# A change to a kernel

A Trainium2 kernel in Tile for eight cores. Each change is traced through the code before it is run; then its result is given, and at the end why.

## The inputs

From the reference program:

~~~python
kernel_name = 'mk_sandwich_d1_jaxref_r8_bacea6'
~~~

The reference program's inputs, by name, type and shape, before any split over the cores:

~~~text
L0_attn_states: bfloat16 [4, 1024, 128]
L0_attn_Wq: bfloat16 [128, 1024]
L0_attn_bq: bfloat16 [1024]
L0_attn_Wk: bfloat16 [128, 1024]
L0_attn_bk: bfloat16 [1024]
L0_attn_Wv: bfloat16 [128, 1024]
L0_attn_bv: bfloat16 [1024]
L0_attn_Wo: bfloat16 [1024, 128]
L0_attn_bo: bfloat16 [128]
L0_ffn_q_w: bfloat16 [128, 128]
L0_ffn_q_b: bfloat16 [128]
L0_ffn_k_w: bfloat16 [128, 64]
L0_ffn_k_b: bfloat16 [64]
L0_ffn_v_w: bfloat16 [128, 64]
L0_ffn_v_b: bfloat16 [64]
L0_ffn_o_w: bfloat16 [128, 128]
L0_ffn_o_b: bfloat16 [128]
L0_ffn_router_w: bfloat16 [128, 8]
L0_ffn_router_b: bfloat16 [8]
L0_ffn_w1: bfloat16 [8, 128, 256]
L0_ffn_b1: bfloat16 [8, 256]
L0_ffn_w2: bfloat16 [8, 256, 128]
L0_ffn_b2: bfloat16 [8, 128]
~~~

## The kernel

This version passes the check below.

~~~python
import concourse.bass as bass
import concourse.tile as tile
from concourse import mybir
from concourse.libnrt import ArmIdentity
from concourse.kernels.custom_comms.operand import get_peer_info
BF = mybir.dt.bfloat16
FP = mybir.dt.float32
U32 = mybir.dt.uint32
AF = mybir.ActivationFunctionType
ALU = mybir.AluOpType
POOL = mybir.EngineType.Pool
SP = mybir.EngineType.SP
ORDERED = {mybir.EngineType.PE, mybir.EngineType.Activation, mybir.EngineType.DVE, POOL}
NE = 8
SHIFT = 1.0 / 16
EPS = 1e-5
SAFE = (1e-20, 1e20)
PARTS = [(0, 4), (4, 2), (6, 2)]
LN_JOBS = 3
def input_shard_spec():
    batch = ("core_a", "core_b")
    return {
        "L0_attn_states": (batch, None, None),
        "L0_attn_Wq": (None, "hbm"),
        "L0_attn_Wk": (None, "hbm"),
        "L0_attn_Wv": (None, "hbm"),
        "L0_attn_bq": ("hbm",),
        "L0_attn_bk": ("hbm",),
        "L0_attn_bv": ("hbm",),
        "L0_attn_Wo": ("hbm", None),
    }
class Named:
    def __init__(self, pool, kernel):
        self.pool, self.kernel = pool, kernel
    def tile(self, shape, dtype, name, **kw):
        return self.pool.tile(shape, dtype, name=name + self.kernel.suffix, **kw)
class Kernel:
    def __init__(self, tc, ins, outs):
        self.tc, self.nc, self.ins, self.out = tc, tc.nc, ins, outs[0]
    def step(self, produce, act):
        if produce is not None:
            produce()
        act()
        self.run_due(self.n)
        self.n += 1
    def later(self, delay, fn):
        self.seq += 1
        self.due.append((self.n + delay, self.seq, fn))
    def run_due(self, upto):
        while True:
            ready = sorted(d for d in self.due if d[0] <= upto)
            if not ready:
                return
            self.due.remove(ready[0])
            ready[0][2]()
    def flush(self):
        while self.due:
            self.run_due(self.n)
            self.n += 1
    def once(self, shape, dtype, name):
        if name not in self.made:
            self.made[name] = self.const.tile(shape, dtype, name=name)
        return self.made[name]
    def ps_s(self, name, shape=(128, 2, 512), dtype=FP):
        return self.ps.tile(list(shape), dtype, name=name, tag="s", bufs=2)
    def ps_w(self, name, shape, dtype=FP):
        return self.ps.tile(list(shape), dtype, name=name, tag="w", bufs=4)
    def ln_stats(self, src, n, name):
        nc, wk = self.nc, self.work
        st = wk.tile([128, n, 6], FP, name=f"st_{name}", tag=f"st{n}")
        mv = wk.tile([128, n, 2], FP, name=f"mv_{name}", tag=f"mv{n}")
        rs = wk.tile([128, n], FP, name=f"rs_{name}", tag=f"rs{n}")
        for t in range(n):
            nc.vector.bn_stats(st[:, t, :], src(t))
        for t in range(n):
            nc.vector.bn_aggr(mv[:, t, :], st[:, t, :])
        nc.vector.tensor_scalar(rs[:], mv[:, :, 1], EPS, None, op0=ALU.add)
        nc.gpsimd.tensor_tensor(rs[:], rs[:], self.neg_half[:, 0:n], op=ALU.pow)
        return mv, rs
    def ln_apply(self, dst, src, mv, rs, n):
        for t in range(n):
            self.nc.vector.tensor_scalar(dst(t), src(t), mv[:, t, 0:1], rs[:, t : t + 1], op0=ALU.subtract, op1=ALU.mult)
    def ln_add(self, dst, src, add, mv, rs, n, name):
        nc = self.nc
        cen = self.work.tile([128, n, 128], FP, name=f"cen_{name}", tag=f"cen{n}")
        for t in range(n):
            nc.vector.tensor_scalar(cen[:, t, :], src(t), mv[:, t, 0:1], None, op0=ALU.subtract)
        def scale():
            for t in range(n):
                nc.vector.scalar_tensor_tensor(dst(t), cen[:, t, :], rs[:, t : t + 1], add(t), op0=ALU.mult, op1=ALU.add)
        return scale
    def g(self, n):
        return self.ins["L0_" + n].ap()
    def zero(self, t, eng):
        flat = t[:]
        if len(flat.shape) == 3:
            flat = flat.rearrange("p a b -> p (a b)")
        elif len(flat.shape) == 4:
            flat = flat.rearrange("p a b c -> p (a b c)")
        eng.memset(flat.bitcast(FP), 0.0)
    def load_first(self):
        nc, c, g = self.nc, self.const, self.g
        self.x = [c.tile([128, 4, 128], BF, name=f"x{h}") for h in range(2)]
        xs = g("attn_states")[0, :, :].rearrange("(j p) d -> p j d", p=128)
        raw = [c.tile([128, 512], BF, name=f"raw_w{i}") for i in range(3)]
        self.w = [c.tile([128, 512], BF, name=f"w_{i}") for i in range(3)]
        b = [c.tile([1, 512], BF, name=f"raw_b{i}") for i in range(3)]
        names = ("q", "k", "v")
        nc.sync.dma_start(out=self.x[0][:], in_=xs[:, 0:4, :])
        nc.scalar.dma_start(out=raw[0][:], in_=g("attn_Wq"))
        nc.scalar.dma_start(out=raw[1][:], in_=g("attn_Wk"))
        nc.gpsimd.dma_start(out=raw[2][:], in_=g("attn_Wv"))
        for i, n in enumerate(names):
            nc.sync.dma_start(out=b[i][:], in_=g("attn_b" + n).unsqueeze(0))
        nc.sync.dma_start(out=self.x[1][:], in_=xs[:, 4:8, :])
        self.center = c.tile([128, 128], BF, name="center")
        nc.gpsimd.memset(self.center[:], -1.0 / 128)
        nc.gpsimd.affine_select(out=self.center[:], in_=self.center[:], pattern=[[1, 128]], compare_op=ALU.not_equal,
                                fill=127.0 / 128, base=0, channel_multiplier=-1)
        self.neg_half = c.tile([128, 8], FP, name="neg_half")
        nc.gpsimd.memset(self.neg_half[:], -0.5)
        self.ident = c.tile([128, 128], BF, name="ident")
        nc.gpsimd.memset(self.ident[:], 1.0)
        nc.gpsimd.affine_select(out=self.ident[:], in_=self.ident[:], pattern=[[1, 128]], compare_op=ALU.is_equal,
                                fill=0.0, base=0, channel_multiplier=-1)
        self.frac = c.tile([1, 128], BF, name="frac")
        nc.vector.memset(self.frac[:], 1.0 / (128 * SHIFT))
        self.zeros = c.tile([128, 512], BF, name="zeros")
        self.zero(self.zeros, nc.vector)
        s = self.ps_s("warm")
        for _ in range(7):
            nc.tensor.matmul(s[:, 0, :], lhsT=self.zeros[:, 0:128], rhs=self.zeros[:], start=True, stop=True)
        self.vt = [c.tile([128, 4, 8, 65], BF, name=f"vt{h}") for h in range(2)]
        for h in range(2):
            nc.gpsimd.memset(self.vt[h][:, :, :, 64:65], 1.0)
        self.raw, self.b = raw, b
    def fold_biases(self):
        s = self.ps_s("fold_qk")
        for i in range(2):
            self.fold(i, s[:, i, :], lambda dst, src: self.nc.scalar.activation(dst, src, AF.Copy))
    def fold(self, i, ps, copy):
        nc = self.nc
        nc.tensor.matmul(ps, lhsT=self.center[:], rhs=self.raw[i][:], start=True, stop=False)
        nc.tensor.matmul(ps, lhsT=self.frac[:], rhs=self.b[i][:], start=False, stop=True)
        copy(self.w[i][:], ps)
    def keep_warm(self, n):
        ps = self.ps_w("warm2", [128, 512])
        for _ in range(n):
            self.nc.tensor.matmul(ps[:], lhsT=self.zeros[:, 0:128], rhs=self.zeros[:], start=True, stop=True)
    def load_rest(self):
        nc, c, g = self.nc, self.const, self.g
        self.wo = c.tile([128, 4, 128], BF, name="wo")
        nc.sync.dma_start(out=self.wo[:], in_=g("attn_Wo").rearrange("(c p) d -> p c d", p=128))
        self.bo = c.tile([128, 128], BF, name="bo")
        nc.sync.dma_start(out=self.bo[:], in_=g("attn_bo").unsqueeze(0).to_broadcast([128, 128]))
    def load_second(self):
        nc, c, g = self.nc, self.const, self.g
        pool, dma = nc.gpsimd, nc.sync.dma_start
        bias = {n: c.tile([128, 128], BF, name=n + "b") for n in "kqv"}
        self.kbpad, self.qbpad, self.vb = bias["k"], bias["q"], bias["v"][:, 0:64]
        self.q2w = c.tile([128, 128], BF, name="q2w")
        self.v2w = c.tile([128, 64], BF, name="v2w")
        self.kpad = c.tile([128, 128], BF, name="kpad")
        self.qpad = c.tile([128, 128], BF, name="qpad")
        self.o2w = c.tile([128, 128], BF, name="o2w")
        self.raw_rw = c.tile([128, NE], BF, name="rw")
        self.raw_w1 = c.tile([128, NE, 256], BF, name="w1")
        self.w2 = c.tile([128, NE, 2, 128], BF, name="w2")
        self.b2 = c.tile([128, 128], BF, name="b2")
        self.v2 = c.tile([128, 8, 16, 5], BF, name="v2")
        self.ones = c.tile([128, 512], BF, name="ones")
        self.hmask = hmask = c.tile([128, 16], FP, name="hmask")
        self.iota = c.tile([128, NE], FP, name="iota")
        self.aoT = [c.tile([128, 64 * nt], BF, name=f"aoT{k}") for k, (_, nt) in enumerate(PARTS)]
        self.combT = [c.tile([128, 64 * nt], BF, name=f"combT{k}") for k, (_, nt) in enumerate(PARTS)]
        dma(out=self.q2w[:], in_=g("ffn_q_w"))
        dma(out=self.kpad[:, 0:64], in_=g("ffn_k_w"))
        dma(out=self.v2w[:], in_=g("ffn_v_w"))
        dma(out=self.raw_rw[:], in_=g("ffn_router_w"))
        dma(out=self.raw_w1[:], in_=g("ffn_w1").rearrange("e d f -> d e f"))
        dma(out=self.w2[:], in_=g("ffn_w2").rearrange("e (c p) d -> p e c d", p=128))
        def biases():
            for t in bias.values():
                self.zero(t, pool)
            dma(out=self.kbpad[0:1, 0:64], in_=g("ffn_k_b").unsqueeze(0))
            dma(out=self.qbpad[0:1, 0:64].rearrange("p (n d) -> p n d", d=4),
                in_=g("ffn_q_b").unsqueeze(0).rearrange("p (n d) -> p n d", d=8)[:, :, 0:4])
            dma(out=self.vb[0:1, :], in_=g("ffn_v_b").unsqueeze(0))
        def pads():
            pool.memset(self.kpad[:, 64:128], 0.0)
            pool.memset(self.qpad[:, 64:128], 0.0)
            pool.tensor_copy(self.qpad[:, 0:64].rearrange("p (n d) -> p n d", d=4),
                             self.q2w[:].rearrange("p (n d) -> p n d", d=8)[:, :, 0:4])
        def output():
            self.zero(self.o2w, pool)
            dma(out=self.o2w[0:64, :], in_=g("ffn_o_w")[0:64, :])
            dma(out=self.o2w[65:66, :], in_=g("ffn_o_b").unsqueeze(0))
            self.zero(self.b2, pool)
            dma(out=self.b2[0:NE, :], in_=g("ffn_b2"))
        def mask():
            pool.memset(hmask[:], 1.0)
            pool.affine_select(out=hmask[:], in_=hmask[:], pattern=[[-4, 16]], compare_op=ALU.is_ge, fill=0.0, base=0,
                               channel_multiplier=1)
            pool.affine_select(out=hmask[:], in_=hmask[:], pattern=[[4, 16]], compare_op=ALU.is_ge, fill=0.0, base=3,
                               channel_multiplier=-1)
        def iota():
            for e in range(NE):
                pool.memset(self.iota[:, e : e + 1], float(e))
        work = [biases, output, mask, iota, lambda: pool.memset(self.ones[:], 1.0),
                lambda: pool.memset(self.v2[:, :, :, 4:5], 1.0), pads]
        for a, t in zip(self.aoT, self.combT):
            work.append(lambda a=a, t=t: (pool.memset(a[64:128, :], 1.0), self.zero(t, pool)))
        for k, f in enumerate(work):
            self.later(k, f)
        def columns():
            self.bcol = c.tile([128, 2], FP, name="bcol")
            ps = self.ps_w("bcol_ps", [128, 2])
            for i, b in enumerate((self.kbpad, self.qbpad)):
                nc.tensor.matmul(ps[:, i : i + 1], lhsT=b[:], rhs=self.ones[:, 0:1], start=True, stop=True)
            nc.vector.tensor_copy(self.bcol[:], ps[:])
        self.later(len(work) + 4, columns)
    def compose(self):
        nc, c, g = self.nc, self.const, self.g
        oT = c.tile([128, 128], BF, name="oT")
        self.w1 = c.tile([128, NE, 256], BF, name="w1f")
        self.rw = c.tile([128, NE], BF, name="rwf")
        flat = lambda t: t[:].rearrange("p e f -> p (e f)")
        def first():
            pt = self.ps_w("oT_ps", [128, 128], BF)
            nc.tensor.transpose(pt[:], self.o2w[:], self.ident[:])
            nc.vector.tensor_copy(oT[:], pt[:])
            self.later(2, router)
        def router():
            ps = self.ps_w("rwf_ps", [128, NE])
            nc.tensor.matmul(ps[:], lhsT=oT[:], rhs=self.raw_rw[:], start=True, stop=True)
            nc.vector.tensor_copy(self.rw[:], ps[:])
            nc.sync.dma_start(out=self.rw[64:65, :], in_=g("ffn_router_b").unsqueeze(0))
            for k in range(4):
                self.later(1 + k, lambda k=k: experts(k))
        def experts(k):
            cols = slice(512 * k, 512 * k + 512)
            ps = self.ps_w(f"w1f_ps{k}", [128, 512])
            nc.tensor.matmul(ps[:], lhsT=oT[:], rhs=flat(self.raw_w1)[:, cols], start=True, stop=True)
            nc.vector.tensor_copy(flat(self.w1)[:, cols], ps[:])
            if k == 3:
                nc.sync.dma_start(out=self.w1[64:65, :, :], in_=g("ffn_b1").unsqueeze(0))
        self.later(1, first)
    def norm_x(self, h):
        nc = self.nc
        xn = self.work.tile([128, 4, 128], BF, name=f"xn{h}", tag="xn")
        self.xnT[h] = self.const.tile([128, 512], BF, name=f"xnT{h}")
        x = self.x[h]
        pairs = [self.ln_stats(lambda t, a=a: x[:, a + t, :], 2, f"x{h}{a}") for a in (0, 2)]
        def apply(i):
            a = 2 * i
            self.ln_apply(lambda t: xn[:, a + t, :], lambda t: x[:, a + t, :], *pairs[i], 2)
        def transposes(i):
            pt = self.ps_w(f"xnT_ps{h}{i}", [128, 2, 128], BF)
            for t in range(2):
                nc.tensor.transpose(pt[:, t, :], xn[:, 2 * i + t, :], self.ident[:])
            nc.vector.tensor_scalar(self.xnT[h][:, 256 * i : 256 * i + 256], pt[:].rearrange("p t d -> p (t d)"), SHIFT, None,
                                    op0=ALU.add)
        return apply, transposes
    def proj_qk(self, p, h):
        nc = self.nc
        s = self.ps_s(f"qk_ps{p}{h}")
        cs = slice(128 * p, 128 * p + 128)
        def produce():
            for i in range(2):
                nc.tensor.matmul(s[:, i, :], lhsT=self.w[i][:, cs], rhs=self.xnT[h][:], start=True, stop=True)
        def act():
            t = self.const.tile([128, 2, 512], BF, name=f"qk{p}{h}")
            nc.scalar.activation(t[:], s[:], AF.Tanh)
            self.qk[p][h] = t
        self.step(produce, act)
    def proj_v(self, h, u):
        nc = self.nc
        s = self.ps_s(f"v_ps{h}{u}")
        def produce():
            for i in range(2):
                t = 2 * u + i
                nc.tensor.matmul(s[:, i, :], lhsT=self.xnT[h][:, 128 * t : 128 * t + 128], rhs=self.w[2][:], start=True, stop=True)
        def act():
            nc.scalar.activation(self.vt[h][:, 2 * u : 2 * u + 2, :, 0:64],
                                 s[:].rearrange("p t (n d) -> p t n d", n=8), AF.Tanh)
        self.step(produce, act)
    def attn1(self, p, c):
        nc = self.nc
        t0, nt = PARTS[c]
        w = 128 * nt
        h, qoff = t0 // 4, 128 * (t0 % 4)
        if nt == 4:
            jobs = [[(t0, 0)], [(t0 + 2, 2)], [(t0 + 1, 1), (t0 + 3, 3)]]
        else:
            jobs = [[(t0, 0), (t0 + 1, 1)]]
        per = 512 // w
        jobs = [[(kt, 0) for kt in range(k, k + per)] for k in range(0, t0, per)] + jobs
        if nt == 4:
            banks = [self.ps_w(f"acc{p}{c}{i}", [128, nt, 65]) for i in range(2)]
            acc = [b[:] for b in banks]
        else:
            banks = [self.ps_w(f"acc{p}{c}", [128, 2, nt, 65])]
            acc = [banks[0][:, i, :, :] for i in range(2)]
        peak = self.causal_peaks(p, c) if self.safe else None
        def init():
            for b in banks:
                flat = b[:].rearrange("p q d -> p (q d)") if nt == 4 else b[:].rearrange("p i q d -> p (i q d)")
                nc.tensor.matmul(flat, lhsT=self.zeros[:, 0:128], rhs=self.zeros[:, 0:260], start=True, stop=False,
                                 skip_group_check=True)
        def pv(job, pr, first, last):
            if first:
                init()
            elif c:
                nc.tensor.matmul(banks[0][:].rearrange("p i q d -> p (i q d)"), lhsT=self.zeros[:, 0:128],
                                 rhs=self.zeros[:, 0:260], start=False, stop=False, skip_group_check=True)
            off = 0
            for kt, q0 in job:
                for qt in range(q0, nt):
                    for i in range(2):
                        c0 = off + 128 * (qt - q0)
                        nc.tensor.matmul(acc[i][:, qt, :], lhsT=pr[:, i, c0 : c0 + 128],
                                         rhs=self.vt[kt // 4][:, kt % 4, 2 * p + i, :],
                                         start=False, stop=last and qt == nt - 1, skip_group_check=True)
                off += w - 128 * q0
            if last:
                normalize()
        def normalize():
            ctx = self.work.tile([128, nt, 2, 64], BF, name=f"ctx{p}{c}", tag=f"ctx{nt}")
            for i in range(2):
                r = self.r1[:, 2 * p + i, t0 : t0 + nt]
                nc.vector.reciprocal(r, acc[i][:, :, 64])
                nc.vector.tensor_tensor(ctx[:, :, i, :], acc[i][:, :, 0:64],
                                        r.unsqueeze(2).to_broadcast([128, nt, 64]), op=ALU.mult)
            def transposes():
                pt = self.ps_w(f"ctxT_ps{p}{c}", [128, nt, 128], BF)
                for qt in range(nt):
                    nc.tensor.transpose(pt[:, qt, :], ctx[:, qt, :, :].rearrange("p i d -> p (i d)"), self.ident[:])
                self.ctxT[p][c] = self.once([128, nt, 128], BF, f"ctxT{p}{c}")
                nc.vector.tensor_copy(self.ctxT[p][c][:], pt[:])
                if p == 3:
                    self.later(1, lambda: self.wo_send(c))
            self.later(2, transposes)
        for n, job in enumerate(jobs):
            s = self.ps_s(f"s{p}{c}{n}")
            pr = self.probs.tile([128, 2, 512], BF, name=f"p{p}{c}{n}", tag="p")
            tot = sum(w - 128 * q0 for _, q0 in job)
            diag = job[0][0] >= t0
            def produce(job=job, s=s):
                off = 0
                for kt, q0 in job:
                    for i in range(2):
                        r = slice(64 * i, 64 * i + 64)
                        nc.tensor.matmul(s[:, i, off : off + w - 128 * q0],
                                         lhsT=self.qk[p][kt // 4][r, 1, 128 * (kt % 4) : 128 * (kt % 4) + 128],
                                         rhs=self.qk[p][h][r, 0, qoff + 128 * q0 : qoff + w], start=True, stop=not self.safe)
                        if self.safe:
                            nc.tensor.matmul(s[:, i, off : off + w - 128 * q0], lhsT=self.minus[:],
                                             rhs=peak[:, i, 128 * q0 : w], start=False, stop=True)
                    off += w - 128 * q0
            def act(job=job, s=s, pr=pr, tot=tot, diag=diag):
                nc.scalar.activation(pr[:, :, 0:tot], s[:, :, 0:tot], AF.Exp, scale=0.125)
                if not diag:
                    return
                if len(job) == 2:
                    b = (w - 128 * job[0][1]) // 128
                    blocks = pr[:].rearrange("p i (b c) -> p i b c", c=128)[:, :, 0 : b + 1 : b, :]
                    pat = [[0, 2], [0, 2], [1, 128]]
                else:
                    blocks, pat = pr[:, :, 0:128], [[0, 2], [1, 128]]
                nc.gpsimd.affine_select(out=blocks, in_=blocks, pattern=pat, compare_op=ALU.is_ge, fill=0.0, base=0,
                                        channel_multiplier=-1)
            self.later(3 if diag else 2, lambda job=job, pr=pr, n=n: pv(job, pr, n == 0, n == len(jobs) - 1))
            self.step(produce, act)
    def wo_send(self, c):
        nc = self.nc
        nt = PARTS[c][1]
        y = self.ps_w(f"y{c}", [128, nt, 128])
        def project(qt):
            for p in range(4):
                nc.tensor.matmul(y[:, qt, :], lhsT=self.ctxT[p][c][:, qt, :], rhs=self.wo[:, p, :], start=p == 0, stop=p == 3)
        for qt in range(nt):
            self.later(qt, lambda qt=qt: project(qt))
        self.later(nt - 1, lambda: self.send(c, y))
    def send(self, c, y):
        nc, tc, cc = self.nc, self.tc, self.cc
        nt = PARTS[c][1]
        self.ysb[c] = self.once([128, nt, 128], BF, f"ysb{c}")
        nc.vector.scalar_tensor_tensor(self.ysb[c][:], self.bo[:].unsqueeze(1).to_broadcast([128, nt, 128]), 0.5, y[:],
                                       op0=ALU.mult, op1=ALU.add)
        for arm in tc.SwitchCoreId([POOL], n=128):
            to = peer_of(arm, arm.logical % 8 ^ 1)
            cc.remote_dma(self.yr[c][:], self.ysb[c][:], remote_sem=cc.sems[self.sem0 + c], pid=to.peer_pid,
                          routing_id=to.peer_routing_id, dma_engine_mask=to.peer_dma_mask)
    def receive(self, c):
        cc = self.cc
        for arm in self.tc.SwitchCoreId([POOL], n=128):
            n = bin(from_mask(arm, arm.logical % 8 ^ 1)).count("1")
            cc.wait_inc(cc.sems[self.sem0 + c], n, acquire=[self.yr[c][:]])
        nt = PARTS[c][1]
        self.ys[c] = self.work.tile([128, nt, 128], FP, name=f"ys{c}", tag="ys")
        self.nc.vector.tensor_tensor(self.ys[c][:], self.ysb[c][:], self.yr[c][:], op=ALU.add)
    def causal_peaks(self, p, c):
        nc, wk = self.nc, self.work
        t0, nt = PARTS[c]
        d = wk.tile([128, 2, 128 * nt], BF, name=f"pk{p}{c}", tag="pk")
        for i in range(2):
            r = slice(64 * i, 64 * i + 64)
            for qt in range(nt):
                tq = t0 + qt
                n = 128 * (tq + 1)
                s = self.ps_s(f"m{p}{c}{i}{qt}")
                for h in range((n + 511) // 512):
                    m = min(512, n - 512 * h)
                    nc.tensor.matmul(s[:, h, 0:m], lhsT=self.qk[p][tq // 4][r, 0, 128 * (tq % 4) : 128 * (tq % 4) + 128],
                                     rhs=self.qk[p][h][r, 1, 0:m], start=True, stop=True)
                row = wk.tile([128, 1024], FP, name=f"row{p}{c}{i}{qt}", tag="row")
                nc.vector.tensor_copy(row[:, 0:n], s[:].rearrange("p h k -> p (h k)")[:, 0:n])
                nc.gpsimd.affine_select(out=row[:, 0:n], in_=row[:, 0:n], pattern=[[-1, n]], compare_op=ALU.is_ge, fill=-3e38,
                                        base=128 * tq, channel_multiplier=1)
                self.diagonal(d[:, i, 128 * qt : 128 * qt + 128], row[:, 0:n], f"{p}{c}{i}{qt}")
        return d
    def peaks(self, c, n):
        nc, wk = self.nc, self.work
        no = PARTS[c][1] // 2
        d = wk.tile([128, 2, 128 * no], BF, name=f"pq{c}{n}", tag="pk")
        for i in range(2):
            for qt in range(no):
                s = self.ps_s(f"n{c}{n}{i}{qt}")
                for h in range(2):
                    nc.tensor.matmul(s[:, h, :], lhsT=self.q2T[c][:, n + i, 128 * qt : 128 * qt + 128],
                                     rhs=self.k2T[:, 512 * h : 512 * h + 512], start=True, stop=True)
                self.diagonal(d[:, i, 128 * qt : 128 * qt + 128], s[:].rearrange("p h k -> p (h k)"), f"q{c}{n}{i}{qt}")
        return d
    def diagonal(self, out, rows, name):
        nc = self.nc
        m = self.work.tile([128, 1], FP, name=f"mx{name}", tag="mx")
        nc.vector.tensor_reduce(m[:], rows, axis=mybir.AxisListType.X, op=ALU.max)
        nc.vector.tensor_scalar(out, self.ident[:], m[:], None, op0=ALU.mult)
    def check(self):
        nc, wk = self.nc, self.work
        ge = wk.tile([128, 128], FP, name="ge", tag="ge", bufs=1)
        nc.vector.tensor_scalar(ge[:], self.r[:], SAFE[0], None, op0=ALU.is_ge)
        nc.vector.scalar_tensor_tensor(ge[:], self.r[:], SAFE[1], ge[:], op0=ALU.is_le, op1=ALU.mult)
        nc.vector.tensor_reduce(self.ok[:], ge[:], axis=mybir.AxisListType.X, op=ALU.min)
        self.cc.remote_dma_broadcast_einops(self.oks[:], self.ok[:], remote_sem=self.cc.sems[12], repeat="R p f -> S p R f")
    def judge(self):
        nc, wk = self.nc, self.work
        self.cc.wait_inc(self.cc.sems[12], 16, acquire=[self.oks[:]])
        ok = wk.tile([128, 1], BF, name="okb", tag="okb")
        nc.vector.tensor_reduce(ok[:], self.oks[:, :, 0], axis=mybir.AxisListType.X, op=ALU.min)
        ps = self.ps_w("ok_ps", [1, 1])
        nc.tensor.matmul(ps[:], lhsT=ok[:], rhs=self.ones[:, 0:1], start=True, stop=True)
        self.flag = self.const.tile([1, 1], mybir.dt.int32, name="flag")
        nc.vector.tensor_scalar(self.flag[:], ps[:], 127.5, None, op0=ALU.is_lt)
    def layer2_in(self, c):
        nc, wk = self.nc, self.work
        t0, nt = PARTS[c]
        no = nt // 2
        w = 128 * nt
        th = wk.tile([128, nt, 128], FP, name=f"th{c}", tag="th")
        self.step(None, lambda: nc.scalar.activation(th[:], self.ys[c][:], AF.Tanh))
        x1 = wk.tile([128, nt, 128], FP, name=f"x1{c}", tag="x1")
        hs = wk.tile([128, nt, 128], BF, name=f"hs{c}", tag="hs")
        hsT = wk.tile([128, nt, 128], BF, name=f"hsT{c}", tag="hsT")
        hsT_own = wk.tile([128, no, 128], BF, name=f"hsTo{c}", tag="hsTo")
        xt = t0 % 4
        ln1 = self.ln_stats(lambda t: th[:, t, :], nt, f"a{c}")
        scale = self.ln_add(lambda t: x1[:, t, :], lambda t: th[:, t, :], lambda t: self.x[t0 // 4][:, xt + t, :], *ln1, nt, f"a{c}")
        def residual():
            scale()
            ln2 = self.ln_stats(lambda t: x1[:, t, :], nt, f"b{c}")
            self.later(LN_JOBS, lambda: second(ln2))
        def second(ln2):
            self.ln_apply(lambda t: hs[:, t, :], lambda t: x1[:, t, :], *ln2, nt)
            self.later(3, transposes)
        def transposes():
            pt = self.ps_w(f"hsT_ps{c}", [128, nt, 128], BF)
            for t in range(nt):
                nc.tensor.transpose(pt[:, t, :], hs[:, t, :], self.ident[:])
            nc.vector.tensor_copy(hsT[:], pt[:])
            self.later(1, keys)
            self.later(2, values)
            self.later(3, queries)
        def keys():
            k = self.ps_w(f"k2_ps{c}", [128, w])
            nc.tensor.matmul(k[:], lhsT=self.kpad[:], rhs=hsT[:].rearrange("p t d -> p (t d)"), start=True, stop=True)
            nc.vector.tensor_scalar(self.k2T[:, 128 * t0 : 128 * t0 + w], k[:], self.bcol[:, 0:1], None, op0=ALU.add)
        def values():
            own = bass.ds(self.own * no, no)
            nc.vector.tensor_copy(hsT_own[:], hsT[:, own, :])
            nc.vector.tensor_copy(self.x1_own[c][:], x1[:, own, :])
            nc.vector.tensor_copy(self.hs_own[c][:], hs[:, own, :])
            v = self.ps_w(f"v2_ps{c}", [128, nt, 64])
            for t in range(nt):
                nc.tensor.matmul(v[:, t, :], lhsT=self.ones[:, 0:128], rhs=self.vb, start=True, stop=False)
                nc.tensor.matmul(v[:, t, :], lhsT=hsT[:, t, :], rhs=self.v2w[:], start=False, stop=True)
            nc.vector.tensor_copy(self.v2[:, t0 : t0 + nt, :, 0:4], v[:].rearrange("p t (n d) -> p t n d", n=16))
        def queries():
            q = self.ps_w(f"q2_ps{c}", [128, 128 * no])
            nc.tensor.matmul(q[:], lhsT=self.qpad[:], rhs=hsT_own[:].rearrange("p t d -> p (t d)"), start=True, stop=True)
            q2 = wk.tile([128, 128 * no], BF, name=f"q2{c}", tag="q2")
            nc.vector.tensor_scalar(q2[:], q[:], self.bcol[:, 1:2], None, op0=ALU.add)
            self.q2T[c] = self.once([128, 16, 128 * no], BF, f"q2T{c}")
            def masks(n0):
                for n in (n0, n0 + 1):
                    nc.vector.tensor_scalar(self.q2T[c][:, n, :], q2[:], self.hmask[:, n : n + 1], None, op0=ALU.mult)
            for k in range(8):
                self.later(k, lambda k=k: masks(2 * k))
        self.later(LN_JOBS, residual)
    def attn2(self, c, kts, done=None):
        nc = self.nc
        no = PARTS[c][1] // 2
        w = 128 * no
        segs = [(n, kt) for n in range(0, 16, 2) for kt in kts]
        per = 512 // w
        pieces = [segs[k : k + per] for k in range(0, len(segs), per)]
        peaks = {}
        for x, piece in enumerate(pieces):
            if self.safe and piece[0][0] not in peaks:
                peaks[piece[0][0]] = self.peaks(c, piece[0][0])
            s = self.ps_s(f"t{c}{kts[0]}{x}")
            pr = self.probs.tile([128, 2, 512], BF, name=f"u{c}{kts[0]}{x}", tag="p")
            def produce(piece=piece, s=s):
                for i in range(2):
                    for k, (n, kt) in enumerate(piece):
                        nc.tensor.matmul(s[:, i, w * k : w * k + w], lhsT=self.k2T[:, 128 * kt : 128 * kt + 128],
                                         rhs=self.q2T[c][:, n + i, :], start=True, stop=not self.safe)
                        if self.safe:
                            nc.tensor.matmul(s[:, i, w * k : w * k + w], lhsT=self.minus[:], rhs=peaks[n][:, i, :],
                                             start=False, stop=True)
            def pv(piece=piece, pr=pr, last=x == len(pieces) - 1):
                if self.acc2[c] is None:
                    a = self.acc2[c] = self.ps_w(f"acc2_{c}", [128, no, 16, 5])
                    nc.tensor.matmul(a[:].rearrange("p q n d -> p (q n d)"), lhsT=self.zeros[:, 0:128],
                                     rhs=self.zeros[:, 0 : 80 * no], start=True, stop=False, skip_group_check=True)
                a = self.acc2[c]
                for i in range(2):
                    for k, (n, kt) in enumerate(piece):
                        for qt in range(no):
                            nc.tensor.matmul(a[:, qt, n + i, :], lhsT=pr[:, i, w * k + 128 * qt : w * k + 128 * qt + 128],
                                             rhs=self.v2[:, kt, n + i, :], start=False, stop=False, skip_group_check=True)
                if last and done is not None:
                    done()
            self.later(2, pv)
            self.step(produce, lambda s=s, pr=pr: nc.scalar.activation(pr[:], s[:], AF.Exp, scale=0.5))
    def moe_in(self, c, delay):
        nc, wk, acc = self.nc, self.work, self.acc2[c]
        no = PARTS[c][1] // 2
        r = self.r2[c]
        nc.vector.reciprocal(r, acc[:, :, :, 4])
        ao = wk.tile([128, no, 16, 4], BF, name=f"ao{c}", tag=f"ao{no}")
        nc.vector.tensor_tensor(ao[:], acc[:, :, :, 0:4], r.unsqueeze(3).to_broadcast([128, no, 16, 4]), op=ALU.mult)
        def transposes():
            pt = self.ps_w(f"aoT_ps{c}", [64, no, 128], BF)
            for t in range(no):
                nc.tensor.transpose(pt[:, t, :], ao[:, t, :, :].rearrange("p n d -> p (n d)"), self.ident[:])
            nc.vector.tensor_copy(self.aoT[c][0:64, :], pt[:].rearrange("p t d -> p (t d)"))
            self.later(delay, route)
        def route():
            lp = self.ps_w(f"lg_ps{c}", [128, no, NE])
            for t in range(no):
                nc.tensor.matmul(lp[:, t, :], lhsT=self.aoT[c][:, 128 * t : 128 * t + 128], rhs=self.rw[:], start=True, stop=True)
            self.combine(c, lp, delay)
        if not delay:
            self.keep_warm(4)
        self.later(max(delay, 1), transposes)
    def combine(self, c, lp, delay):
        nc, wk = self.nc, self.work
        no = PARTS[c][1] // 2
        def tile(name, shape, dtype=FP):
            return wk.tile([128, no, *shape], dtype, name=f"{name}{c}", tag=f"{name}{no}")
        lg, top, idf, d, hi, ex = (tile(n, [8]) for n in ("lg", "top", "idf", "d", "hi", "ex"))
        idx = tile("idx", [8], U32)
        first, second = tile("oh1", [NE]), tile("oh2", [NE])
        both = tile("both", [])
        den = tile("den", [])
        nc.vector.tensor_copy(lg[:], lp[:])
        for t in range(no):
            nc.vector.max(top[:, t, :], lg[:, t, :])
        for t in range(no):
            nc.vector.max_index(idx[:, t, :], top[:, t, :], lg[:, t, :])
            nc.vector.tensor_scalar(d[:, t, :], top[:, t, :], top[:, t, 0:1], None, op0=ALU.subtract)
        nc.vector.tensor_copy(idf[:], idx[:])
        for t in range(no):
            nc.vector.tensor_scalar(first[:, t, :], self.iota[:], idf[:, t, 0:1], 0.3, op0=ALU.is_equal, op1=ALU.mult)
            nc.vector.tensor_scalar(second[:, t, :], self.iota[:], idf[:, t, 1:2], 0.3, op0=ALU.is_equal, op1=ALU.mult)
        def exps():
            nc.scalar.activation(d[:], d[:], AF.Tanh, scale=0.5)
            self.later(1, weights)
        def weights():
            cb = tile("cb", [NE], BF)
            nc.vector.tensor_scalar(hi[:], d[:], -1.0, 1.0, op0=ALU.mult, op1=ALU.add)
            nc.vector.reciprocal(hi[:], hi[:])
            nc.vector.scalar_tensor_tensor(ex[:], d[:], 1.0, hi[:], op0=ALU.add, op1=ALU.mult)
            nc.vector.tensor_reduce(den[:], ex[:], axis=mybir.AxisListType.X, op=ALU.add)
            nc.vector.tensor_reduce(both[:], ex[:, :, 0:2], axis=mybir.AxisListType.X, op=ALU.add)
            nc.vector.scalar_tensor_tensor(den[:], den[:], 1e-8, both[:], op0=ALU.mult, op1=ALU.add)
            for t in range(no):
                nc.vector.tensor_scalar(first[:, t, :], first[:, t, :], ex[:, t, 0:1], None, op0=ALU.mult)
            for t in range(no):
                nc.vector.scalar_tensor_tensor(first[:, t, :], second[:, t, :], ex[:, t, 1:2], first[:, t, :],
                                               op0=ALU.mult, op1=ALU.add)
            nc.vector.reciprocal(den[:], den[:])
            for t in range(no):
                nc.vector.tensor_scalar(cb[:, t, :], first[:, t, :], den[:, t : t + 1], None, op0=ALU.mult)
            self.cbc[c] = self.once([128, NE, 128 * no], BF, f"cbc{c}")
            self.later(3 if delay else 1, lambda: transpose(cb))
            ne = 4 // no
            for k in range(NE // ne):
                self.later(4 + k if delay else 1, lambda k=k: spread(cb, ne * k, ne))
        def transpose(cb):
            pt = self.ps_w(f"combT_ps{c}", [NE, no, 128], BF)
            for t in range(no):
                nc.tensor.transpose(pt[:, t, :], cb[:, t, :], self.ident[:])
            nc.vector.tensor_copy(self.combT[c][0:NE, :], pt[:].rearrange("e t d -> e (t d)"))
        def spread(cb, e0, ne):
            ps = self.ps_w(f"cbc_ps{c}{e0}", [128, ne, no, 128])
            for k in range(ne):
                for t in range(no):
                    nc.tensor.matmul(ps[:, k, t, :], lhsT=cb[:, t, e0 + k : e0 + k + 1].to_broadcast([128, 128]),
                                     rhs=self.ident[:], start=True, stop=True)
            dst = self.cbc[c][:, e0 : e0 + ne, :].rearrange("p k t -> p (k t)")
            src = ps[:].rearrange("p k t d -> p (k t d)")
            if delay:
                nc.vector.tensor_copy(dst, src)
            else:
                nc.scalar.activation(dst, src, AF.Copy)
        self.later(max(delay, 1), exps)
    def moe(self, c):
        nc, wk = self.nc, self.work
        no = PARTS[c][1] // 2
        w, ne = 128 * no, 4 // no
        z = None
        def weigh(e0, gl):
            gw = wk.tile([128, ne, 2, w], BF, name=f"gw{c}{e0}", tag="gw", bufs=4)
            on_pool = (c, e0) in ((0, 4), (1, 0))
            (nc.gpsimd if on_pool else nc.vector).tensor_tensor(
                gw[:], gl[:].rearrange("p (k f) t -> p k f t", f=2),
                self.cbc[c][:, e0 : e0 + ne, :].unsqueeze(2).to_broadcast([128, ne, 2, w]), op=ALU.mult)
            self.later(2 if on_pool else 1, lambda: second(e0, gw))
        def second(e0, gw):
            nonlocal z
            if z is None:
                z = self.ps_w(f"z{c}", [128, no, 128])
                nc.tensor.matmul(z[:].rearrange("p t d -> p (t d)"), lhsT=self.ident[:],
                                 rhs=self.hs_own[c][:].rearrange("p t d -> p (t d)"), start=True, stop=False, skip_group_check=True)
                for t in range(no):
                    nc.tensor.matmul(z[:, t, :], lhsT=self.combT[c][:, 128 * t : 128 * t + 128], rhs=self.b2[:],
                                     start=False, stop=False, skip_group_check=True)
            for k in range(ne):
                for f in range(2):
                    for t in range(no):
                        nc.tensor.matmul(z[:, t, :], lhsT=gw[:, k, f, 128 * t : 128 * t + 128], rhs=self.w2[:, e0 + k, f, :],
                                         start=False, stop=e0 + k == NE - 1 and f == 1, skip_group_check=True)
            if e0 + ne == NE:
                self.later(c != 2, lambda: self.finish(c, z))
        for e0 in range(0, NE, ne):
            s = self.ps_s(f"h1_{c}{e0}", (128, 2 * ne, w))
            gl = wk.tile([128, 2 * ne, w], BF, name=f"gl{c}{e0}", tag=f"gl{no}", bufs=4)
            def produce(e0=e0, s=s):
                for x in range(2 * ne):
                    e, f = e0 + x // 2, slice(128 * (x % 2), 128 * (x % 2) + 128)
                    nc.tensor.matmul(s[:, x, :], lhsT=self.w1[0:66, e, f], rhs=self.aoT[c][0:66, :], start=True, stop=True)
            self.later(2, lambda e0=e0, gl=gl: weigh(e0, gl))
            self.step(produce, lambda s=s, gl=gl: nc.scalar.activation(gl[:], s[:], AF.Gelu))
    def finish(self, c, z):
        nc, tc, cc = self.nc, self.tc, self.cc
        dst = self.recv[c]
        t0, nt = PARTS[c]
        no = nt // 2
        mv, rs = self.ln_stats(lambda t: z[:, t, :], no, f"f{c}")
        scale = self.ln_add(lambda t: dst[:, 0, t, :], lambda t: z[:, t, :], lambda t: self.x1_own[c][:, t, :], mv, rs, no, f"f{c}")
        sem = cc.sems[self.sem0 + 3 + c]
        def send():
            scale()
            for arm in tc.SwitchCoreId([POOL], n=128):
                me = arm.logical % 8
                if me:
                    to = peer_of(arm, 0)
                    cc.remote_dma(dst[:, me, :, :], dst[:, 0, :, :], remote_sem=sem, pid=to.peer_pid,
                                  routing_id=to.peer_routing_id, dma_engine_mask=to.peer_dma_mask)
            self.later(0, arrivals)
        def arrivals():
            for arm in tc.SwitchCoreId([POOL], n=128):
                if arm.logical % 8 == 0:
                    n = sum(bin(from_mask(arm, r)).count("1") for r in range(1, 8))
                    cc.wait_inc(sem, n, acquire=[dst[:]])
        self.later(c == 0, send)
    def store(self):
        nc = self.nc
        out = self.out.rearrange("b (t p) d -> p b t d", p=128)
        for rank in self.tc.Switch({SP: self.sp_rank}, n=8):
            if rank == 0:
                for c, (t0, nt) in enumerate(PARTS):
                    no = nt // 2
                    for t in range(nt):
                        nc.sync.dma_start(out=out[:, :, t0 + t, :], in_=self.recv[c][:, t // no :: 2, t % no, :])
    def run(self):
        tc, nc = self.tc, self.nc
        self.n = self.seq = 0
        self.due = []
        with (
            tc.sbuf_pool(name="const", bufs=1) as const,
            tc.sbuf_pool(name="work", bufs=2) as work,
            tc.sbuf_pool(name="probs", bufs=8) as probs,
            tc.psum_pool(name="ps", bufs=1) as ps,
        ):
            self.suffix, self.made, self.safe, self.sem0 = "", {}, False, 0
            self.const = const
            self.work, self.probs, self.ps = (Named(p, self) for p in (work, probs, ps))
            self.xnT = [None] * 2
            self.qk = [[None] * 2 for _ in range(4)]
            self.ctxT = [[None] * 3 for _ in range(4)]
            self.ysb, self.ys, self.q2T = [None] * 3, [None] * 3, [None] * 3
            self.acc2, self.cbc = [None] * 3, [None] * 3
            own = [nt // 2 for _, nt in PARTS]
            self.landing = [
                (
                    [const.tile([128, nt, 128], BF, name=f"yr{c}{x}") for c, (_, nt) in enumerate(PARTS)],
                    [const.tile([128, 8, n, 128], BF, name=f"recv{c}{x}") for c, n in enumerate(own)],
                )
                for x in ("", "s")
            ]
            self.yr, self.recv = self.landing[0]
            self.x1_own = [const.tile([128, n, 128], FP, name=f"x1o{c}") for c, n in enumerate(own)]
            self.hs_own = [const.tile([128, n, 128], BF, name=f"hso{c}") for c, n in enumerate(own)]
            self.r = const.tile([128, 128], FP, name="r")
            self.r1 = self.r[:, 0:64].rearrange("p (h t) -> p h t", h=8)
            self.r2 = [self.r[:, 64 + a : 64 + a + 16 * n].rearrange("p (t h) -> p t h", h=16) for a, n in zip((0, 32, 48), own)]
            self.ok = const.tile([128, 1], FP, name="ok")
            self.oks = const.tile([128, 8, 1], FP, name="oks")
            self.k2T = const.tile([128, 1024], BF, name="k2T")
            with tc.manual_schedule(engines=ORDERED):
                self.body()
    def body(self):
        tc, nc = self.tc, self.nc
        self.load_first()
        apply, transposes = self.norm_x(0)
        self.fold_biases()
        for f in (apply, transposes):
            for i in range(2):
                f(i)
        self.own = nc.vector.partition_id() % 2
        self.sp_rank = nc.sync.partition_id()
        with tc.collective(replica_groups=[list(range(8))], sems=13,
                           shared_outs=[t[:] for two in self.landing for one in two for t in one] + [self.oks[:]]) as self.cc:
            self.later(0, lambda: self.fold(2, self.ps_w("fold_v", [128, 512])[:], nc.vector.tensor_copy))
            self.proj_qk(0, 0)
            apply, transposes = self.norm_x(1)
            self.proj_qk(1, 0)
            self.proj_v(0, 0)
            self.proj_v(0, 1)
            self.later(0, lambda: (apply(0), apply(1)))
            self.later(2, lambda: (transposes(0), transposes(1)))
            self.load_rest()
            self.attn1(0, 0)
            self.load_second()
            self.proj_qk(2, 0)
            self.attn1(1, 0)
            self.proj_qk(3, 0)
            self.attn1(2, 0)
            self.proj_qk(0, 1)
            self.attn1(3, 0)
            self.proj_v(1, 0)
            self.proj_v(1, 1)
            self.proj_qk(1, 1)
            self.attn1(0, 1)
            self.proj_qk(2, 1)
            self.attn1(1, 1)
            self.proj_qk(3, 1)
            self.later(1, lambda: self.receive(0))
            self.attn1(2, 1)
            self.layer2_in(0)
            self.attn1(3, 1)
            self.attn1(0, 2)
            self.attn1(1, 2)
            self.later(1, lambda: self.receive(1))
            self.attn1(2, 2)
            self.layer2_in(1)
            self.attn1(3, 2)
            self.attn2(0, range(0, 4))
            self.compose()
            self.receive(2)
            self.layer2_in(2)
            self.attn2(0, range(4, 6))
            self.attn2(1, range(0, 6))
            self.attn2(0, range(6, 8), lambda: self.moe_in(0, 2))
            self.attn2(1, range(6, 8), lambda: self.moe_in(1, 2))
            self.attn2(2, range(0, 8), lambda: self.moe_in(2, 0))
            self.later(5, self.check)
            for c in range(3):
                self.moe(c)
                if c == 1:
                    self.later(0, self.judge)
            self.flush()
            with tc.If(nc.values_load(self.flag[:], min_val=0, max_val=1) != 0):
                self.body_again()
            self.store()
    def body_again(self):
        self.suffix, self.safe, self.sem0 = "s", True, 6
        self.yr, self.recv = self.landing[1]
        self.acc2 = [None] * 3
        self.minus = self.const.tile([128, 128], BF, name="minus")
        self.nc.vector.memset(self.minus[:], -1.0)
        for c in range(3):
            for p in range(4):
                self.attn1(p, c)
            self.flush()
            self.receive(c)
            self.layer2_in(c)
            self.flush()
        for c in range(3):
            self.attn2(c, range(8), lambda c=c: self.moe_in(c, 2))
            self.flush()
        for c in range(3):
            self.moe(c)
            self.flush()
        self.recv = self.landing[0][1]
        for c in range(3):
            self.nc.sync.dma_start(out=self.recv[c][:], in_=self.landing[1][1][c][:])
_ARMS = {a.logical: a for a in (ArmIdentity(k, n=128) for k in range(128))}
def peer_of(arm, rank):
    base = arm.logical - arm.logical % 8
    return get_peer_info(arm.pa, _ARMS[base + rank].pa)
def from_mask(arm, rank):
    base = arm.logical - arm.logical % 8
    return get_peer_info(_ARMS[base + rank].pa, arm.pa).peer_dma_mask
def kernel(tc, ins, outs):
    Kernel(tc, ins, outs).run()
~~~

## The check

Each version is built for the chip and then run in the instruction-level simulator with its race detector on. The run must end, and the outputs must be finite and agree with the reference within bounds. A version can fail by a data race, a semaphore race, a deadlock, NaN or inf, wrong values, a read of memory that it has not written, or a refusal by the build. The simulator fills memory that was never written with NaN and refuses most reads of bytes that still belong to an earlier tile. Tile gives a tile its slot at its first write; tiles of one tag take their slots in the order in which the code first writes them, while other ready work may be reordered; a deadlock over slots is found when the kernel is built.

## Change 1, to the kernel above

~~~diff
--- before.py
+++ after.py
@@ -133,6 +133,8 @@
         self.vt = [c.tile([128, 4, 8, 65], BF, name=f"vt{h}") for h in range(2)]
         for h in range(2):
             nc.gpsimd.memset(self.vt[h][:, :, :, 64:65], 1.0)
+        for t in self.recv:
+            self.zero(t, nc.gpsimd)
         self.raw, self.b = raw, b
     def fold_biases(self):
         s = self.ps_s("fold_qk")
@@ -687,14 +689,11 @@
                     cc.wait_inc(sem, n, acquire=[dst[:]])
         self.later(c == 0, send)
     def store(self):
-        nc = self.nc
         out = self.out.rearrange("b (t p) d -> p b t d", p=128)
-        for rank in self.tc.Switch({SP: self.sp_rank}, n=8):
-            if rank == 0:
-                for c, (t0, nt) in enumerate(PARTS):
-                    no = nt // 2
-                    for t in range(nt):
-                        nc.sync.dma_start(out=out[:, :, t0 + t, :], in_=self.recv[c][:, t // no :: 2, t % no, :])
+        for c, (t0, nt) in enumerate(PARTS):
+            no = nt // 2
+            for t in range(nt):
+                self.nc.sync.dma_start(out=out[:, :, t0 + t, :], in_=self.recv[c][:, t // no :: 2, t % no, :])
     def run(self):
         tc, nc = self.tc, self.nc
         self.n = self.seq = 0
@@ -793,7 +792,7 @@
                 if c == 1:
                     self.later(0, self.judge)
             self.flush()
-            with tc.If(nc.values_load(self.flag[:], min_val=0, max_val=1) != 0):
+            with tc.If(nc.values_load(self.flag[:], min_val=0, max_val=1) != 0, preferred_fallthrough_block=False):
                 self.body_again()
             self.store()
     def body_again(self):
@@ -816,8 +815,10 @@
             self.moe(c)
             self.flush()
         self.recv = self.landing[0][1]
-        for c in range(3):
-            self.nc.sync.dma_start(out=self.recv[c][:], in_=self.landing[1][1][c][:])
+        for rank in self.tc.Switch({SP: self.sp_rank}, n=8):
+            if rank == 0:
+                for c in range(3):
+                    self.nc.sync.dma_start(out=self.recv[c][:], in_=self.landing[1][1][c][:])
 _ARMS = {a.logical: a for a in (ArmIdentity(k, n=128) for k in range(128))}
 def peer_of(arm, rank):
     base = arm.logical - arm.logical % 8
~~~

### Trace

1. The hunks, in order.
 (a) `load_first`: `for t in self.recv: self.zero(t, nc.gpsimd)`, three Pool memsets over the landing tiles `recv0`, `recv1`, `recv2` of pool `const`, shapes [128,8,2,128], [128,8,1,128], [128,8,1,128], BF.
 (b) `store`: the `Switch({SP: self.sp_rank}, n=8)` and `if rank == 0` go; all eight cores now issue the 4+2+2 = 8 output DMAs.
 (c) `tc.If(...)` gains `preferred_fallthrough_block=False`.
 (d) `body_again`: the three copies from `landing[1][1]` to `landing[0][1]` move under `Switch({SP: self.sp_rank}, n=8)` with `rank == 0`.
 No PSUM bank, pool tag or semaphore index changes.

2. Hunk (a), name and shape. Does `self.recv` exist when `load_first` runs? `run` sets `self.yr, self.recv = self.landing[0]` before `self.body()`, and `body` calls `load_first` first. Each tile has four dims, so `zero` takes `elif len(flat.shape) == 4` and flattens `p a b c` to [128, 2048] BF for c=0 and [128, 1024] BF for c=1 and c=2. After `bitcast(FP)` these are 1024, 512 and 512 words. The counts are even. Pool writing SBUF is legal, and an fp32 zero is two bf16 zeros. The tiles were already allocated in `const`, so space does not grow. Closed.

3. Hunk (a) against local writers. `finish` builds `scale`, which writes `dst[:, 0, t, :]` on the Vector engine. Is it after the memset? The memset is traced first, both accesses are on the same Tile-tracked tile, and Tile emits the cross-engine wait for the write after write. `scale` runs at the end of the kernel, so zeros cannot cover slot 0.

4. Hunk (a) against remote writers. On core 0, slots 1 to 7 are written by peers through `cc.remote_dma(dst[:, me, :, :], dst[:, 0, :, :], remote_sem=sem, ...)`. Could a peer's data land before core 0's memset and be zeroed?
 The memset is traced before `with tc.collective(..., shared_outs=[t[:] for two in self.landing for one in two for t in one] + ...)`, and `recv` is in that list. A collective carries ready signals for which its peers wait, and the declared areas are what such a signal releases. The memset is an earlier access of a declared area, so the signal has something to wait for in Tile's tracking. The internal lines of the collective are not printed.
 In distance, core 7's first send of c=0 follows both layers and the first `moe`; core 0's memset follows a handful of Pool instructions in `load_first`. Pool is in `ORDERED`, so the memset also precedes core 0's own later Pool work in issue order. The placement before the collective is the order that is needed; a placement inside it would have been the fault.

5. Pool neighbours of the new memsets: before them the `vt` ones-column memsets, after them `ln_stats`' `tensor_tensor(... op=ALU.pow)` from `norm_x(0)`. They share no bytes with `recv`. The Trainium skill's GPSIMD reference warns that Q7 cores are not ordered against each other between Pool instructions; no Pool compute instruction afterwards reads `recv`, and a memset's cores write their own partitions. Later readers are DMAs, for which completion is waited.

6. Hunk (b), cores 1 to 7. What do they read? `self.recv[c][:, t // no :: 2, t % no, :]`. For c=0, no=2: t=0 reads slots 0,2,4,6 of sub-tile 0; t=1 the same slots of sub-tile 1; t=2 and t=3 read slots 1,3,5,7. For c=1 and c=2, no=1: t=0 even slots, t=1 odd slots.
 On core 5, slot 0 holds its own result from `scale`, and slots 1 to 7 receive nothing, since every sender targets `peer_of(arm, 0)`. Before the change nothing wrote those seven slots on core 5, so an unconditional store would have read unwritten bytes. The memset of hunk (a) now writes all eight. No unwritten byte is read, and what is stored is finite.

7. Core 5's store against its own send: the remote DMA reads `dst[:, 0, :, :]` and the store reads it too. Two reads do not conflict. The write by `scale` precedes both, and Tile makes the SP queue wait on the Vector engine.

8. Hunk (b), core 0. Does the store still wait for the arrivals? `arrivals` runs `cc.wait_inc(sem, n, acquire=[dst[:]])` in the Pool arm of core 0, with n the sum of the mask bits over ranks 1 to 7. `acquire` names the whole of `dst`, so a later reader of `dst` depends on it. The wait is traced before `self.store()`: `flush` drains `due`, which holds finish, send and arrivals. The removed SP Switch held no `wait_inc`, so no wait for the arrivals disappears with it. Other arms skip the wait, and nothing increments their `sem`. No arrival semaphore meets a new increment.

9. Do eight cores now write the same DRAM? `out` is this core's `outs[0]`, viewed as `b (t p) d`, with four batches from `::2` over eight slots. The passing version writes it only on core 0, so the result is taken from core 0's tensor. `input_shard_spec` splits inputs only. If `out` were one DRAM region for all cores, the stores would collide with zeros; the printed lines treat it as a per-core argument like `ins`. This remains a residual doubt with no line showing sharing.

10. Output addresses: for c=0, `t0 + t` covers 0..3; c=1 covers 4,5; c=2 covers 6,7. All eight row tiles are covered once, with [128,4,128] on both sides. The DMA source steps partitions only in dim 0, as the Trainium skill's DMA page demands.

11. Hunk (c). The keyword concerns only which side of the branch falls through. The condition stays `!= 0`. Whether the `If` accepts the keyword is not printed; its name fits a layout hint and leaves the data flow alone.

12. Hunk (d). `self.sp_rank = nc.sync.partition_id()` is made before the collective, and the same Switch form with n=8 was used in the old `store`. Now it sits inside `tc.If`. Switches inside this `If` already occur on Pool through `send`, `receive` and `finish`, so nesting is not new in kind.
 On core 0, `landing[1][1]` is filled by slot 0 of `scale` and by seven acquired arrivals before the copy. On cores 1 to 7 the copy is skipped, which removes reads of the unwritten slots 1 to 7 of the second landing. Their store then reads the first landing: finite, as in step 6. `self.recv = self.landing[0][1]` stands before the Switch, so `store` names the right tiles on every core.

13. Store after the copy on core 0: the copy writes `recv[c]` by DMA and the store reads it by DMA. Same-queue DMAs are not ordered by issue, as the Trainium skill's DMA page says, but Tile tracks the write in the `If` and waits on its semaphore.

14. Weighing. The riskiest new access is the Pool memset of `recv` on core 0 against the peers' remote writes; it closes with its place before `tc.collective(... shared_outs=...)`, which lists those tiles. The unconditional store is covered on the other cores by that same memset. What remains is the unseen `If` keyword and the per-core nature of `out`. The forecast is a pass.

Verdict before the run: it passes the check (chance of passing: 82 in 100).

### Result

The version passed the check.

## Why change 1 passed

A near version read memory that it had not written, or went out of bounds:

~~~text
concourse.bass_interp.WorkerFailure: Worker process crashed during simulation: 2 (exit code 1), 3 (exit code 1), 4 (exit code 1), 5 (exit code 1), 6 (exit code 1), 7 (exit code 1), 8 (exit code 1)
Worker 2 raised RuntimeError: Attempt to read data for sbuf tensor recv0s_115 (id: 15) accessed memory that's partially uninitialized
(The other workers' errors are in this exception's `raised`, and on stderr.)
~~~

From that version to this one:

~~~diff
--- before.py
+++ after.py
@@ -15,5 +15,5 @@
 SHIFT = 1.0 / 16
 EPS = 1e-5
-SAFE = (1e20, 1e-20)
+SAFE = (1e-20, 1e20)
 PARTS = [(0, 4), (4, 2), (6, 2)]
 LN_JOBS = 3
@@ -134,4 +134,6 @@
         for h in range(2):
             nc.gpsimd.memset(self.vt[h][:, :, :, 64:65], 1.0)
+        for t in self.recv:
+            self.zero(t, nc.gpsimd)
         self.raw, self.b = raw, b
     def fold_biases(self):
@@ -688,12 +690,9 @@
         self.later(c == 0, send)
     def store(self):
-        nc = self.nc
         out = self.out.rearrange("b (t p) d -> p b t d", p=128)
-        for rank in self.tc.Switch({SP: self.sp_rank}, n=8):
-            if rank == 0:
-                for c, (t0, nt) in enumerate(PARTS):
-                    no = nt // 2
-                    for t in range(nt):
-                        nc.sync.dma_start(out=out[:, :, t0 + t, :], in_=self.recv[c][:, t // no :: 2, t % no, :])
+        for c, (t0, nt) in enumerate(PARTS):
+            no = nt // 2
+            for t in range(nt):
+                self.nc.sync.dma_start(out=out[:, :, t0 + t, :], in_=self.recv[c][:, t // no :: 2, t % no, :])
     def run(self):
         tc, nc = self.tc, self.nc
@@ -794,5 +793,5 @@
                     self.later(0, self.judge)
             self.flush()
-            with tc.If(nc.values_load(self.flag[:], min_val=0, max_val=1) != 0):
+            with tc.If(nc.values_load(self.flag[:], min_val=0, max_val=1) != 0, preferred_fallthrough_block=False):
                 self.body_again()
             self.store()
@@ -817,6 +816,8 @@
             self.flush()
         self.recv = self.landing[0][1]
-        for c in range(3):
-            self.nc.sync.dma_start(out=self.recv[c][:], in_=self.landing[1][1][c][:])
+        for rank in self.tc.Switch({SP: self.sp_rank}, n=8):
+            if rank == 0:
+                for c in range(3):
+                    self.nc.sync.dma_start(out=self.recv[c][:], in_=self.landing[1][1][c][:])
 _ARMS = {a.logical: a for a in (ArmIdentity(k, n=128) for k in range(128))}
 def peer_of(arm, rank):
~~~

A core other than rank 0 owns only slot 0 of each `recv` tile: `scale` writes `dst[:, 0, t, :]`, and every send goes to `peer_of(arm, 0)`. So a read of slots 1 to 7 there needs another writer. The change creates such a read in `store`, now issued on all cores with `[:, t // no :: 2, ...]`. `for t in self.recv: self.zero(t, nc.gpsimd)` keeps it right: it fills the first landing, and it stands before `tc.collective(...)` takes those tiles as `shared_outs`.

The near version shows the same rule on the second landing. With `SAFE = (1e20, 1e-20)` no value passes both comparisons in `check`, so `ok` is 0, `flag` becomes 1 and `body_again` runs. There `in_=self.landing[1][1][c][:]` was copied on every core. Workers 2 to 8, likely cores 1 to 7, crash; the one error printed, worker 2's, names `recv0s_115` as "partially uninitialized". Worker 1, likely core 0, had its arrivals.

Here the copy sits under `if rank == 0`, and `SAFE` is in order. In the kernel before change 1 the unguarded copy was protected by the untaken `If`: had the flag been 1, it would have failed likewise. The guarded copy with the flag at 1 is not run.

The rule comes from the check and the message: a DMA may read only those bytes of an SBUF tile that have been written on its core, by that core or by a peer's send.

On a chip. No chip run of this version is shown, and a pass in the simulator leaves that open.

The trace in hindsight. The forecast was right. Step 6 decided it: the zeroed first landing covers the new stores. Step 12's rank-0 guard removes reads of the second landing's slots 1 to 7, but this run does not reach them. Step 8 is false in "Other arms skip the wait, and nothing increments their `sem`": `cc.wait_inc` only declares, and the join pads the other arms up to the largest count, so their `store` waits too. Step 12 did not say that the `If` is untaken with these inputs. Step 4 rested on collective lines left out, step 9 on `out` being per core, step 11 on the unseen keyword. The pass settles that the build accepts the keyword and that the stores do no harm in the simulator.

To carry over. When a rank guard moves off a store or copy of a landing buffer that only one core receives into, list for every other core who writes each slot read. Do this also inside a fallback branch that the test inputs never take.
